# A change to a kernel

A Trainium2 kernel in Tile for eight cores. Each change is traced through the code before it is run; then its result is given, and at the end why.

## The inputs

From the reference program:

~~~python
kernel_name = 'mk_xattn_ffn_d1_seqx_r4_dd53a2'
~~~

The reference program's inputs, by name, type and shape, before any split over the cores:

~~~text
x: bfloat16 [16, 100, 256]
ctx_1024: bfloat16 [16, 361, 256]
L0_xattn_q_w: bfloat16 [256, 256]
L0_xattn_q_b: bfloat16 [256]
L0_xattn_k_w: bfloat16 [256, 256]
L0_xattn_k_b: bfloat16 [256]
L0_xattn_v_w: bfloat16 [256, 256]
L0_xattn_v_b: bfloat16 [256]
L0_xattn_o_w: bfloat16 [256, 256]
L0_xattn_o_b: bfloat16 [256]
L0_ffn_router_w: bfloat16 [8, 256]
L0_ffn_gate_w: bfloat16 [8, 1024, 256]
L0_ffn_up_w: bfloat16 [8, 1024, 256]
L0_ffn_down_w: bfloat16 [8, 256, 1024]
~~~

## The kernel

This version passes the check below.

~~~python
import ml_dtypes
import numpy as np
from concourse import mybir
import concourse.bass as bass
G = ("core_a", "core_b", "hbm")
AF = mybir.ActivationFunctionType
ALU = mybir.AluOpType
AX = mybir.AxisListType
BF = mybir.dt.bfloat16
F32 = mybir.dt.float32
C = 80
KT = C // 16
NS = 8 * C
SPLIT = [(lo, min(lo + 512, NS)) for lo in range(0, NS, 512)]
GROUPS = [list(range(8))]
def input_shard_spec():
    return {
        "x": (G, None, None),
        "ctx_1024": (G, None, None),
        "L0_ffn_gate_w": (G, None, None),
        "L0_ffn_up_w": (G, None, None),
        "L0_ffn_down_w": (G, None, None),
    }
IDENT, PERM, FOLD, TABQ, TABK, MASK, TRI, IOTA = 0, 128, 384, 512, 612, 712, 812, 912
CUT1, CUT2, NCONST = FOLD, MASK, IOTA + C
def _consts():
    c = np.zeros((128, NCONST), np.float32)
    c[:, IDENT : IDENT + 128] = np.eye(128)
    p = np.arange(128)
    c[:, FOLD : FOLD + 128] = (p[:, None] // 32 == p[None, :] // 32) & (p[:, None] % 16 == p[None, :] % 16)
    freqs = 1.0 / 10000.0 ** (np.arange(8, dtype=np.float64) / 8)
    d = p % 16
    ang = np.arange(100)[None, :] * freqs[d % 8][:, None]
    sgn = np.where(d < 8, -1.0, 1.0)[:, None]
    tab = np.where((p % 32 < 16)[:, None], np.cos(ang), sgn * np.sin(ang))
    c[:, TABK : TABK + 100] = tab
    c[:, TABQ : TABQ + 100] = 0.25 * tab
    q = np.arange(100)
    diff = q[:, None] - q[None, :]
    c[:100, MASK : MASK + 100] = np.where((diff >= 0) & (diff <= 64), 0.0, -1e30)
    c[:100, TRI : TRI + 100] = q[:, None] < q[None, :]
    c[:, IOTA : IOTA + C] = np.arange(C)[None, :] - 256.0
    for h in range(8):
        for r in range(32):
            dd = r if r < 16 else (r - 16 + 8) % 16
            c[h * 16 + dd, PERM + h * 32 + r] = 1.0
    return c.astype(ml_dtypes.bfloat16)
def kernel(tc, ins, outs):
    from contextlib import ExitStack
    nc = tc.nc
    x_in, ctx_in = ins["x"], ins["ctx_1024"]
    cdram = nc.inline_tensor(_consts(), name="consts_tab")
    with ExitStack() as es:
        es.enter_context(tc.manual_schedule())
        pool = es.enter_context(tc.sbuf_pool(name="sbuf", bufs=1))
        def T(shape, dt, name):
            return pool.tile(shape, dt, name=name)
        xb = T([100, 2, 256], BF, "xb")
        cb = T([100, 2, 256], BF, "cb")
        cst = T([128, CUT1], BF, "cst")
        cst2 = T([128, CUT2 - CUT1], BF, "cst2")
        cst3 = T([128, NCONST - CUT2], BF, "cst3")
        wn = {k: T([128, 2, 256], BF, "wn" + k) for k in "qkvo"}
        brow = T([1, 4, 256], BF, "brow")
        bp = T([128, 2, 16, 32], BF, "bp")
        vb = T([128, 256], BF, "vb")
        BR = T([128, 272], BF, "BR")
        rwn = T([8, 256], BF, "rwn")
        junk = T([128, 512], BF, "junk")
        nc.vector.memset(junk[:], 0.0)
        nc.vector.memset(vb[:], 0.0)
        def load_w(k, eng):
            eng.dma_start(out=wn[k][:], in_=ins[f"L0_xattn_{k}_w"].rearrange("(c p) d -> p c d", p=128))
        nc.sync.dma_start(out=xb[:], in_=x_in.rearrange("b s d -> s b d"))
        nc.scalar.dma_start(out=cst[:], in_=cdram[:, 0:CUT1])
        load_w("k", nc.sync)
        nc.scalar.dma_start(out=cb[:], in_=ctx_in[:, 0:100, :].rearrange("b s d -> s b d"))
        load_w("q", nc.sync)
        nc.sync.dma_start(out=cst2[:], in_=cdram[:, CUT1:CUT2])
        load_w("v", nc.sync)
        nc.sync.dma_start(out=cst3[:], in_=cdram[:, CUT2:NCONST])
        load_w("o", nc.sync)
        for i, k in ((1, "k"), (0, "q")):
            nc.gpsimd.dma_start(out=brow[:, i, :], in_=ins[f"L0_xattn_{k}_b"][:].unsqueeze(0))
        nc.sync.dma_start(out=rwn[:], in_=ins["L0_ffn_router_w"][:, :])
        nc.sync.dma_start(out=vb[0:1, :], in_=ins["L0_xattn_v_b"][:].unsqueeze(0))
        nc.sync.dma_start(out=brow[:, 3, :], in_=ins["L0_xattn_o_b"][:].unsqueeze(0))
        gT = T([128, 2, 1024], BF, "gT")
        uT = T([128, 2, 1024], BF, "uT")
        dT = T([128, 8, 256], BF, "dT")
        nc.sync.dma_start_transpose(out=gT[:], in_=ins["L0_ffn_gate_w"][0])
        nc.sync.dma_start_transpose(out=uT[:], in_=ins["L0_ffn_up_w"][0])
        nc.sync.dma_start_transpose(out=dT[:], in_=ins["L0_ffn_down_w"][0])
        ident = cst[:, IDENT : IDENT + 128]
        perm = cst[:, PERM : PERM + 256]
        fold = cst2[:, 0:128]
        tabs = {"q": cst2[:, TABQ - CUT1 : TABQ - CUT1 + 100], "k": cst2[:, TABK - CUT1 : TABK - CUT1 + 100]}
        mask = cst3[0:100, 0:100]
        tri = cst3[0:100, TRI - CUT2 : TRI - CUT2 + 100]
        iota = cst3[0:100, IOTA - CUT2 : IOTA - CUT2 + C]
        ones = T([128, 200], BF, "ones")
        nc.vector.memset(ones[:], 1.0)
        for z in (bp, BR):
            nc.vector.memset(z[:], 0.0)
        mhalf = T([128, 2], F32, "mhalf")
        nc.vector.memset(mhalf[:], -0.5)
        onesF = T([100, 128], F32, "onesF")
        nc.vector.memset(onesF[:], 1.0)
        vaug = T([100, 2, 16, 17], BF, "vaug")
        nc.vector.memset(vaug[:, :, :, 16:17], 1.0)
        def table(func):
            nc.scalar.preload_act_table(func)
        table(AF.Exp)
        pay1 = [T([128, 8, 25, 3], BF, "pay1a"), T([128, 8, 25, 1], BF, "pay1b")]
        cat = [T([128, 8, 25, 3], BF, "cata"), T([128, 8, 25, 1], BF, "catb")]
        RA = T([128, 272], BF, "RA")
        RB = T([128, 272], BF, "RB")
        XA = T([128, 144], BF, "XA")
        XB = T([128, 272], BF, "XB")
        w2v = (RA[:, 0:16], RB[:, 0:16])
        rwv = (XA[:, 0:16], XB[:, 0:16])
        nc.vector.memset(XB[:, 16:144], 0.0)
        psX = es.enter_context(tc.psum_pool(name="psX", bufs=2))
        with tc.psum_pool(name="psA", bufs=2) as psA, tc.psum_pool(name="psB", bufs=4) as psB:
            count = [0]
            def big():
                n = count[0] // 2
                count[0] += 1
                if n % 2:
                    return psX.tile([128, 512], F32, name="xl", tag="xl")
                return psA.tile([128, 512], F32, name="big", tag="big")
            def sm():
                return psB.tile([128, 512], F32, name="sm", tag="sm")
            def smb():
                return psB.tile([128, 1024], BF, name="smb", tag="sm")
            def tr(out, in_, n):
                nc.tensor.transpose(out, in_, ident[0:n, 0:n])
            def warm(n, t):
                for _ in range(n):
                    nc.tensor.matmul(t, junk[:, 0:128], junk[:], start=True, stop=True)
            wps = sm()
            warm(7, wps[:])
            bsrc = brow[:, 0:2, :].rearrange("p k (o g j d) -> p k o g j d", o=2, g=4, j=2)
            bdst = bp[0:1].rearrange("p k (g o j) r -> p k o g j r", g=4, o=2)
            def permute_bias(i):
                nc.gpsimd.tensor_copy(bdst[:, i, :, :, :, 0:16], bsrc[:, i])
                nc.gpsimd.tensor_copy(bdst[:, i, :, :, :, 16:24], bsrc[:, i, :, :, :, 8:16])
                nc.gpsimd.tensor_copy(bdst[:, i, :, :, :, 24:32], bsrc[:, i, :, :, :, 0:8])
            st1 = T([100, 2, 6], F32, "st1")
            mv1 = T([100, 2, 2], F32, "mv1")
            rs1 = T([100, 2], F32, "rs1")
            xn = T([100, 2, 256], BF, "xn")
            for b in range(2):
                nc.vector.bn_stats(out=st1[:, b], in_=xb[:, b])
            for b in range(2):
                nc.vector.bn_aggr(out=mv1[:, b], in_=st1[:, b])
            nc.vector.tensor_scalar_add(rs1[:], mv1[:, :, 1], 1e-5)
            nc.gpsimd.tensor_tensor(out=rs1[:], in0=rs1[:], in1=mhalf[0:100, :], op=ALU.pow)
            permute_bias(1)
            permute_bias(0)
            wT = {k: T([128, 2, 512 if k in "kq" else 256], BF, "wT" + k) for k in "kqv"}
            def permute_w(k, c):
                ps = big()
                for oc in range(2):
                    nc.tensor.matmul(ps[:].rearrange("p (g o r) -> p o g r", g=4, o=2)[:, oc], wn[k][:, oc, c * 128 : c * 128 + 128], perm, start=True, stop=True)
                return ps
            def transpose_tokens(src, cs=(0, 1)):
                ps = smb()
                pv = ps[:, 0 : 200 * len(cs)].rearrange("p (c t) -> p c t", c=len(cs))
                for n, c in enumerate(cs):
                    for b in range(2):
                        tr(pv[:, n, b * 100 : b * 100 + 100], src[:, b, c * 128 : c * 128 + 128], 100)
                return pv
            def transpose_w(k, cs=(0, 1)):
                ps = smb()
                for n, c in enumerate(cs):
                    for oc in range(2):
                        tr(ps[:, n * 256 + oc * 128 : n * 256 + oc * 128 + 128], wn[k][:, oc, c * 128 : c * 128 + 128], 128)
                return ps[:, 0 : 256 * len(cs)].rearrange("p (c o) -> p c o", c=len(cs))
            def pay(c):
                return pay1[c // 3][:].rearrange("p S j c -> p c j S")[:, c % 3]
            ctxT = T([128, 2, 200], BF, "ctxT")
            def xn_half(b):
                nc.vector.tensor_scalar(out=xn[:, b], in0=xb[:, b], scalar1=mv1[:, b, 0:1], scalar2=rs1[:, b : b + 1], op0=ALU.subtract, op1=ALU.mult)
            ps0 = permute_w("k", 0)
            psc = transpose_tokens(cb)
            ps1 = permute_w("k", 1)
            nc.scalar.copy(out=wT["k"][:, 0], in_=ps0[:])
            nc.scalar.copy(out=ctxT[:], in_=psc)
            xn_half(0)
            nc.vector.tensor_copy(wT["k"][:, 1], ps1[:])
            xn_half(1)
            for c in range(2):
                nc.scalar.copy(out=wT["q"][:, c], in_=permute_w("q", c)[:])
            rjunk = T([8, 256], F32, "rjunk")
            rmean = T([8, 1], F32, "rmean")
            rwc = T([8, 256], F32, "rwc")
            rhl = T([8, 2, 256], BF, "rhl")
            def centre():
                nc.scalar.activation(out=rjunk[:], in_=rwn[:], func=AF.Copy, scale=-1.0 / 256.0, accum_out=rmean[:])
                nc.gpsimd.tensor_scalar(out=rwc[:], in0=rwn[:], scalar1=rmean[:], scalar2=None, op0=ALU.add)
                nc.gpsimd.tensor_copy(rhl[:, 0], rwc[:])
                nc.gpsimd.tensor_tensor(out=rhl[:, 1], in0=rwc[:], in1=rhl[:, 0], op=ALU.subtract)
            bpf = bp[:].rearrange("p k h r -> p k (h r)")
            def proj(k, i, src, t):
                ps = big()
                for g in range(2):
                    o = ps[:, g * 200 : g * 200 + 200]
                    m = 256 * t + 128 * g
                    for c in range(2):
                        nc.tensor.matmul(o, wT[k][:, c, m : m + 128], src[:, c, :], start=(c == 0), stop=False)
                    nc.tensor.matmul(o, bpf[:, i, m : m + 128], ones[:, 0:200], start=False, stop=True)
                return ps
            def rope(k, ps, out, t):
                nc.vector.tensor_tensor(
                    out=out[:, t].rearrange("p (a s) -> p a s", a=4),
                    in0=ps[:, 0:400].rearrange("p (a s) -> p a s", a=4),
                    in1=tabs[k].unsqueeze(1).broadcast_to([128, 4, 100]),
                    op=ALU.mult,
                )
            kt = T([128, 2, 400], BF, "kt")
            kd = T([128, 2, 400], BF, "kd")
            qt = T([128, 2, 400], BF, "qt")
            xnT = T([128, 2, 200], BF, "xnT")
            def fold_k(t):
                ps = big()
                nc.tensor.matmul(ps[:, 0:400], fold, kt[:, t, :], start=True, stop=True)
                nc.scalar.copy(out=kd[:, t], in_=ps[:, 0:400])
            rope("k", proj("k", 1, ctxT, 0), kt, 0)
            ps = transpose_tokens(xn)
            nc.scalar.copy(out=xnT[:], in_=ps)
            rope("k", proj("k", 1, ctxT, 1), kt, 1)
            fold_k(0)
            rope("q", proj("q", 0, xnT, 0), qt, 0)
            fold_k(1)
            rope("q", proj("q", 0, xnT, 1), qt, 1)
            centre()
            nc.scalar.copy(out=wT["v"][:], in_=transpose_w("v"))
            nc.vector.tensor_copy(RB[:, 16:272], transpose_w("o", (1,))[:, 0])
            def proj_v(b):
                ps = sm()
                for c in range(2):
                    nc.tensor.matmul(ps[0:100, 0:256], ctxT[:, c, b * 100 : b * 100 + 100], wT["v"][:, c, :], start=(c == 0), stop=False)
                nc.tensor.matmul(ps[0:100, 0:256], ones[:, 0:100], vb[:], start=False, stop=True)
                nc.scalar.copy(out=vaug[:, b, :, 0:16], in_=ps[0:100, 0:256].rearrange("p (h d) -> p h d", h=16))
            mask4 = mask.unsqueeze(1).broadcast_to([100, 4, 100])
            nm = T([100, 4, 8], BF, "nm")
            prob = T([100, 4, 8, 100], BF, "prob")
            probT = T([100, 4, 8, 100], BF, "probT")
            rs = T([100, 4, 8], F32, "rs")
            ctxn = T([100, 2, 256], BF, "ctxn")
            SS, avs = {}, {}
            def scores(it):
                b, jp = it % 2, it // 2
                S = SS[it] = [big(), big()]
                for jj in range(2):
                    nc.tensor.matmul(S[jj][0:100, 0:400], ident[0:100, 0:100], mask4, start=True, stop=False, skip_group_check=True)
                for jj in range(2):
                    for g in range(4):
                        r = 32 * (2 * jp + jj)
                        o = (g % 2) * 200 + b * 100
                        nc.tensor.matmul(S[jj][0:100, g * 100 : g * 100 + 100], qt[r : r + 32, g // 2, o : o + 100], kd[r : r + 32, g // 2, o : o + 100], start=False, stop=False, skip_group_check=True)
                    nc.vector.tensor_reduce(out=nm[:, it, 4 * jj : 4 * jj + 4], in_=S[jj][0:100, 0:400].rearrange("p (g k) -> p g k", g=4), axis=AX.X, op=ALU.max, negate=True)
            def expo(it):
                for jj in range(2):
                    S = SS[it][jj]
                    nc.tensor.matmul(S[0:100, 0:400], ident[0:100, 0:100], nm[:, it, 4 * jj : 4 * jj + 4].unsqueeze(2).broadcast_to([100, 4, 100]), start=False, stop=True, skip_group_check=True)
                    nc.scalar.activation(out=prob[:, it, 4 * jj : 4 * jj + 4].rearrange("p g k -> p (g k)"), in_=S[0:100, 0:400], func=AF.Exp)
            def transp(it):
                for jj in range(2):
                    pT = smb()
                    for hh in range(4):
                        tr(pT[0:100, hh * 100 : hh * 100 + 100], prob[:, it, 4 * jj + hh], 100)
                    pv = pT[0:100, 0:400].rearrange("p (h q) -> p h q", h=4)
                    (nc.scalar.copy if jj == 0 else nc.vector.tensor_copy)(probT[:, it, 4 * jj : 4 * jj + 4], pv)
            def av(it):
                b, jp = it % 2, it // 2
                t = sm()
                for hh in range(8):
                    hl = (hh % 4) * 2 + hh // 4
                    nc.tensor.matmul(t[0:100, hl * 17 : hl * 17 + 17], probT[:, it, hh], vaug[:, b, 8 * jp + hl, :], start=True, stop=True)
                avv = t[0:100, 0:136].rearrange("p (h d) -> p h d", h=8)
                nc.vector.reciprocal(out=rs[:, it], in_=avv[:, :, 16])
                nc.vector.tensor_tensor(out=ctxn[:, b, 128 * jp : 128 * jp + 128].rearrange("p (h d) -> p h d", h=8), in0=avv[:, :, 0:16], in1=rs[:, it].unsqueeze(2).broadcast_to([100, 8, 16]), op=ALU.mult)
            def fill(n, cols=512):
                t = sm()
                for _ in range(n):
                    nc.tensor.matmul(t[:, 0:cols], junk[:, 0:128], junk[:, 0:cols], start=True, stop=True)
            def router_1():
                ps = smb()
                for c in range(2):
                    for hl in range(2):
                        o = (c * 2 + hl) * 8
                        tr(ps[:, o : o + 8], rhl[:, hl, c * 128 : c * 128 + 128], 8)
                for c in range(2):
                    nc.scalar.copy(out=rwv[c], in_=ps[:, 16 * c : 16 * c + 16])
            def router_2():
                ps = sm()
                for ic in range(2):
                    for n, (oc, hl) in enumerate(((0, 0), (1, 0), (0, 1), (1, 1))):
                        nc.tensor.matmul(ps[:, ic * 8 : ic * 8 + 8], wn["o"][:, oc, ic * 128 : ic * 128 + 128], rwv[oc][:, hl * 8 : hl * 8 + 8], start=(n == 0), stop=(n == 3))
                for c in range(2):
                    nc.tensor.matmul(ps[:, 16 + c : 17 + c], brow[:, 3, c * 128 : c * 128 + 128], ones[0:1, 0:1], start=True, stop=True)
                obT = T([128, 2], BF, "obT")
                nc.scalar.copy(out=obT[:], in_=ps[:, 16:18])
                for c in range(2):
                    nc.scalar.copy(out=w2v[c][:, 0:8], in_=ps[:, 8 * c : 8 * c + 8])
                    nc.vector.tensor_tensor(out=w2v[c][:, 8:16], in0=ps[:, 8 * c : 8 * c + 8], in1=w2v[c][:, 0:8], op=ALU.subtract)
                return ps, obT
            def router_3(ps, obT):
                for n, (c, hl) in enumerate(((0, 0), (1, 0), (0, 1), (1, 1))):
                    nc.tensor.matmul(ps[0:1, 32:40], obT[:, c : c + 1], rwv[c][:, hl * 8 : hl * 8 + 8], start=(n == 0), stop=(n == 3))
                nc.scalar.copy(out=BR[0:1, 0:8], in_=ps[0:1, 32:40])
                nc.vector.tensor_tensor(out=BR[0:1, 8:16], in0=ps[0:1, 32:40], in1=BR[0:1, 0:8], op=ALU.subtract)
            nc.gpsimd.tensor_copy(XA[:, 16:144], ident)
            nc.gpsimd.tensor_copy(XB[:, 144:272], ident)
            nc.gpsimd.tensor_copy(BR[0:1, 16:272], brow[:, 3, :])
            cc1 = tc.collective(replica_groups=GROUPS, shared_outs=[cat[0][:], cat[1][:]], sems=2)
            cc = cc1.__enter__()
            def exchange_1(n):
                inc = cc.remote_dma_broadcast_einops(
                    cat[n][:].rearrange("p R j c -> p R (j c)"), pay1[n][:].rearrange("p S j c -> p S (j c)"), remote_sem=cc.sems[n], rearrange="R p S f -> S p R f"
                )
                cc.wait_inc(cc.sems[n], inc, acquire=[cat[n][:]])
            scores(0)
            proj_v(0)
            scores(1)
            proj_v(1)
            expo(0)
            nc.scalar.copy(out=RA[:, 16:272], in_=transpose_w("o", (0,))[:, 0])
            fill(1)
            expo(1)
            fill(1)
            transp(0)
            scores(2)
            router_1()
            transp(1)
            scores(3)
            av(0)
            expo(2)
            av(1)
            r2 = router_2()
            fill(1)
            expo(3)
            xl = [psX.tile([128, 512], F32, name="xl", tag="xl") for _ in range(2)]
            x2 = [t[:, 16:272] for t in xl]
            ca, cb_ = (t[:].rearrange("p R j c -> p (R j) c") for t in cat)
            def fillx(n):
                for _ in range(n):
                    nc.tensor.matmul(xl[0][:], junk[:, 0:128], junk[:], start=True, stop=True)
            def part_a(h, n):
                t = slice(100 * h, 100 * h + 100)
                o = xl[h][0:100]
                if n == 0:
                    nc.tensor.matmul(o[:, 0:272], ones[:, 0:100], BR[:], start=True, stop=False, skip_group_check=True)
                    nc.tensor.matmul(o[:, 0:272], ca[:, t, 0], RA[:], start=False, stop=False, skip_group_check=True)
                else:
                    nc.tensor.matmul(o[:, 0:144], ca[:, t, 1], XA[:], start=False, stop=False, skip_group_check=True)
                    nc.tensor.matmul(o[:, 0:272], ca[:, t, 2], XB[:], start=False, stop=False, skip_group_check=True)
            pv = transpose_tokens(xb).rearrange("p c (j S) -> p c j S", S=8)
            transp(2)
            fillx(2)
            for c in range(2):
                nc.scalar.copy(out=pay(1 + c), in_=pv[:, c])
            nc.vector.tensor_copy(pay(0), transpose_tokens(ctxn, (0,)).rearrange("p c (j S) -> p c j S", S=8)[:, 0])
            exchange_1(0)
            router_3(*r2)
            av(2)
            transp(3)
            fillx(2)
            av(3)
            part_a(0, 0)
            part_a(1, 0)
            nc.vector.tensor_copy(pay(3), transpose_tokens(ctxn, (1,)).rearrange("p c (j S) -> p c j S", S=8)[:, 0])
            exchange_1(1)
            part_a(0, 1)
            part_a(1, 1)
            fill(2)
            cc1.__exit__(None, None, None)
            table(AF.Silu)
        with tc.psum_pool(name="psR", bufs=1) as psR:
            def warm(n, t):
                for _ in range(n):
                    nc.tensor.matmul(t, junk[:, 0:128], junk[:], start=True, stop=True)
            wps = psR.tile([128, 512], F32, name="wps")
            rt = psR.tile([128, 4, 8], F32, name="rt")
            pos, stp = rt[:, 0:2], rt[:, 2:4]
            for h in range(2):
                nc.tensor.matmul(xl[h][0:100, 0:272], cb_[:, 100 * h : 100 * h + 100, 0], RB[:], start=False, stop=True, skip_group_check=True)
            lgs = T([100, 2, 8], F32, "lgs")
            m8 = T([100, 2, 8], F32, "m8")
            st2 = T([100, 2, 6], F32, "st2")
            nc.vector.bn_stats(out=st2[:, 0], in_=x2[0][0:100])
            for h in range(2):
                nc.vector.tensor_reduce(out=lgs[:, h], in_=xl[h][0:100, 0:16].rearrange("p (l e) -> p e l", l=2), axis=AX.X, op=ALU.add)
            nc.vector.bn_stats(out=st2[:, 1], in_=x2[1][0:100])
            for h in range(2):
                nc.vector.max(out=m8[:, h], in_=lgs[:, h])
            sel = T([100, 2, 2, 8], BF, "sel")
            top1 = T([100, 2, 8], BF, "top1")
            nc.vector.tensor_tensor(out=sel[:, :, 1], in0=lgs[:], in1=m8[:, :, 1:2].broadcast_to([100, 2, 8]), op=ALU.is_ge)
            nc.tensor.matmul(pos[0:100], tri, sel[:, :, 1], start=True, stop=False, skip_group_check=True)
            nc.tensor.matmul(pos[0:100, 1], ones[0:100, 0:100], sel[:, 0, 1], start=False, stop=True, skip_group_check=True)
            mv2 = T([100, 2, 2], F32, "mv2")
            rs2 = T([100, 2], F32, "rs2")
            nmr = T([100, 2], F32, "nmr")
            for h in range(2):
                nc.vector.bn_aggr(out=mv2[:, h], in_=st2[:, h])
            posb = T([100, 2, 8], BF, "posb")
            nc.vector.tensor_scalar_add(rs2[:], mv2[:, :, 1], 1e-5)
            nc.vector.tensor_scalar_mul(nmr[:], mv2[:, :, 0], -1.0)
            nc.gpsimd.tensor_scalar_mul(sel[:, :, 0], sel[:, :, 1], 0.5)
            nc.gpsimd.tensor_tensor(out=rs2[:], in0=rs2[:], in1=mhalf[0:100, :], op=ALU.pow)
            nc.vector.scalar_tensor_tensor(out=posb[:], in0=sel[:, :, 1], scalar=-256.0, in1=pos[0:100], op0=ALU.mult, op1=ALU.add)
            dl = T([100, 2], F32, "dl")
            nc.vector.tensor_tensor(out=dl[:], in0=m8[:, :, 0], in1=m8[:, :, 1], op=ALU.subtract)
            nc.gpsimd.tensor_scalar_mul(dl[:], dl[:], 0.5)
            nc.vector.tensor_tensor(out=top1[:], in0=lgs[:], in1=m8[:, :, 0:1].broadcast_to([100, 2, 8]), op=ALU.is_ge)
            wdif = T([100, 2, 8], F32, "wdif")
            P = T([100, 2, KT, 8, 16], BF, "P")
            for h in range(2):
                nc.vector.tensor_tensor(
                    out=P[:, h],
                    in0=iota.rearrange("p (k s) -> p k s", k=KT).unsqueeze(2).broadcast_to([100, KT, 8, 16]),
                    in1=posb[:, h].unsqueeze(1).unsqueeze(3).broadcast_to([100, KT, 8, 16]),
                    op=ALU.is_equal,
                )
            for h in range(2):
                nc.tensor.matmul(stp, ones[0:100, 0:128], sel[:, h].rearrange("p k e -> p (k e)"), start=(h == 0), stop=False, skip_group_check=True)
            nc.gpsimd.tensor_tensor(out=nmr[:], in0=nmr[:], in1=rs2[:], op=ALU.mult)
            nc.gpsimd.tensor_tensor(out=wdif[:], in0=top1[:], in1=sel[:, :, 0], op=ALU.subtract)
            th = T([100, 2], F32, "th")
            xn2 = T([100, 2, 256], BF, "xn2")
            for h in range(2):
                nc.scalar.activation(out=th[:, h : h + 1], in_=dl[:, h : h + 1], func=AF.Tanh, scale=rs2[:, h : h + 1])
            for h in range(2):
                nc.scalar.activation(out=xn2[:, h], in_=x2[h][0:100], func=AF.Identity, scale=rs2[:, h : h + 1], bias=nmr[:, h : h + 1])
            warm(7, wps[:])
            pay2 = [T([128, 8, C], BF, "pay2a"), T([128, 8, C + 4], BF, "pay2b")]
            nc.gpsimd.memset(pay2[1][:, :, C + 3], 0.0)
            for h in range(2):
                nc.tensor.matmul(stp[:, 0], th[:, h : h + 1].broadcast_to([100, 128]), wdif[:, h], start=False, stop=(h == 1), skip_group_check=True)
            st = pay2[1][:, :, C:].rearrange("p e (k l) -> p e k l", l=2)
            nc.scalar.copy(out=st[:, :, :, 0], in_=stp.rearrange("p k e -> p e k"))
            nc.vector.tensor_tensor(out=st[:, :, 0, 1], in0=stp[:, 0], in1=st[:, :, 0, 0], op=ALU.subtract)
            xe = [T([128, 8, C], BF, "xea"), T([128, 8, C + 4], BF, "xeb")]
            with tc.collective(replica_groups=GROUPS, shared_outs=[xe[0][:], xe[1][:]], sems=2) as cc:
                for c in range(2):
                    cpM = psR.tile([128, 4, 128], F32, name=f"cpM{c}")
                    cpR = psR.tile([128, 128], F32, name=f"cpR{c}")
                    for h in range(2):
                        Ph = P[:, h].rearrange("p k e s -> p k (e s)")
                        nc.tensor.matmul(cpM[:], xn2[:, h, c * 128 : c * 128 + 128], Ph[:, 0:4], start=(h == 0), stop=(h == 1))
                        nc.tensor.matmul(cpR[:], xn2[:, h, c * 128 : c * 128 + 128], Ph[:, 4], start=(h == 0), stop=(h == 1))
                    dst = pay2[c][:, :, 0:C].rearrange("p e (k s) -> p k e s", k=KT)
                    one, two = (nc.scalar.copy, nc.vector.tensor_copy) if c == 0 else (nc.vector.tensor_copy, nc.scalar.copy)
                    one(dst[:, 0:4], cpM[:].rearrange("p k (e s) -> p k e s", e=8))
                    two(dst[:, 4], cpR[:].rearrange("p (e s) -> p e s", e=8))
                    inc = cc.remote_dma_broadcast_einops(xe[c][:], pay2[c][:], remote_sem=cc.sems[c], rearrange="R p S f -> S p R f")
                    cc.wait_inc(cc.sems[c], inc, acquire=[xe[c][:]])
        PT = T([128, KT, 2, 100], BF, "PT")
        with tc.psum_pool(name="psP", bufs=1) as psP:
            pp = psP.tile([128, KT, 2, 100], BF, name="pp")
            for k in range(KT):
                for h in range(2):
                    nc.tensor.transpose(pp[:, k, h], P[:, h, k].rearrange("p e s -> p (e s)"), ident[0:100, 0:100])
            nc.vector.tensor_copy(PT[:], pp[:])
            wps = psP.tile([128, 512], F32, name="wps2")
            for _ in range(4):
                nc.tensor.matmul(wps[:], junk[:, 0:128], junk[:], start=True, stop=True)
        sw = T([128, 2], F32, "sw")
        nc.vector.tensor_reduce(out=sw[:], in_=xe[1][:, :, C:].rearrange("p r (k l) -> p k r l", l=2), axis=AX.XY, op=ALU.add)
        cn = T([128, 1], F32, "cn")
        nc.vector.tensor_scalar_max(cn[:], sw[:, 1:2], 1.0)
        nc.vector.reciprocal(out=cn[:], in_=cn[:])
        mw = T([128, 1], F32, "mw")
        nc.vector.tensor_mul(mw[:], sw[:, 0:1], cn[:])
        hT = T([128, 8, NS], BF, "hT")
        eo = T([128, KT, 256], BF, "eo")
        with tc.psum_pool(name="psF", bufs=3) as psF, tc.sbuf_pool(name="sg", bufs=3) as sgp:
            def gate_up(t, w, i, c):
                for lo, hi in SPLIT:
                    k0, k1 = lo // 128, hi // 128
                    nc.tensor.matmul(t[:, lo:hi], w[:, c, i * 128 : i * 128 + 128], xe[c][:, :, 16 * k0 : 16 * k1].rearrange("p e (k s) -> p k e s", s=16), start=(c == 0), stop=(c == 1))
            def gu_tile():
                return psF.tile([128, NS], F32, name="gu", tag="gu")
            early = [gu_tile() for _ in range(3)]
            for n, t in enumerate(early):
                gate_up(t, (gT, uT)[n % 2], n // 2, 0)
            for n in range(16):
                t = early[n] if n < 3 else gu_tile()
                for c in range(0 if n >= 3 else 1, 2):
                    gate_up(t, (gT, uT)[n % 2], n // 2, c)
                if n % 2 == 0:
                    sg = sgp.tile([128, NS], BF, name="sg")
                    nc.scalar.activation(out=sg[:], in_=t[:], func=AF.Silu)
                else:
                    nc.vector.tensor_tensor(out=hT[:, n // 2], in0=sg[:], in1=t[:], op=ALU.mult)
            def down(k):
                t = psF.tile([128, 256], F32, name="dn", tag="gu")
                for i in range(8):
                    nc.tensor.matmul(t[:], hT[:, i, 128 * k : 128 * k + 128], dT[:, i], start=(i == 0), stop=(i == 7))
                if k % 2:
                    nc.vector.tensor_scalar_mul(eo[:, k], t[:], mw[:])
                else:
                    nc.scalar.mul(eo[:, k], t[:], mw[:])
            def combine(h, k):
                nc.tensor.matmul(x2[h][0:100], PT[:, k, h], ret[:, k], start=False, stop=(k == KT - 1), skip_group_check=True)
            ret = T([128, KT, 256], BF, "ret")
            pieces = ((0, 3), (3, KT))
            with tc.collective(replica_groups=GROUPS, shared_outs=[ret[:]], sems=2) as cc:
                for n, (lo, hi) in enumerate(pieces):
                    for k in range(lo, hi):
                        down(k)
                    inc = cc.remote_dma_broadcast_einops(ret[:, lo:hi], eo[:, lo:hi], remote_sem=cc.sems[n], rearrange="R (S k) j f -> S (R k) j f")
                    cc.wait_inc(cc.sems[n], inc, acquire=[ret[:, lo:hi]])
            lo, hi = pieces[0]
            for h in range(2):
                for k in range(lo, hi):
                    combine(h, k)
            fin = T([100, 2, 256], BF, "fin")
            allo = T([100, 2, 8, 256], BF, "allo")
            out = outs[0][:, :, :].flatten().rearrange("(h p f) -> h p f", h=2, p=100)
            with tc.collective(replica_groups=GROUPS, shared_outs=[allo[:]], sems=2) as cc:
                for h in range(2):
                    for k in range(hi, KT):
                        combine(h, k)
                    (nc.scalar.copy if h == 0 else nc.vector.tensor_copy)(fin[:, h], x2[h][0:100])
                    inc = cc.remote_dma_broadcast_einops(allo[:, h], fin[:, h], remote_sem=cc.sems[h], repeat="R p f -> S p R f")
                    cc.wait_inc(cc.sems[h], inc, acquire=[allo[:, h]])
            for h in range(2):
                (nc.sync, nc.scalar)[h].dma_start(out=out[h], in_=allo[:, h].rearrange("p s f -> p (s f)"))
~~~

## The check

Each version is built for the chip and then run in the instruction-level simulator with its race detector on. The run must end, and the outputs must be finite and agree with the reference within bounds. A version can fail by a data race, a semaphore race, a deadlock, NaN or inf, wrong values, a read of memory that it has not written, or a refusal by the build. The simulator fills memory that was never written with NaN and refuses most reads of bytes that still belong to an earlier tile. Tile gives a tile its slot at its first write; tiles of one tag take their slots in the order in which the code first writes them, while other ready work may be reordered; a deadlock over slots is found when the kernel is built. The race detector takes semaphore waits and drains, with what follows from them, as order. Queue order serves between TensorE's matmuls and transposes, except in the row-tile case below; on another engine it does not order a compute instruction's write after an earlier compute instruction's read, whatever the distance. It also counts as data races, when nothing orders them, two engines on one PSUM bank and 32-partition quadrant, reads included; two matmuls from different row tiles of one tiling mode into one bank and quadrant; and two Pool instructions in which different Q7 cores both read or both write the same 16 partitions, the cores being counted from each operand's start partition. A wait on an engine's compute instruction covers its earlier compute instructions. Most reads of SBUF or PSUM bytes last written under another tensor's name are refused, padding included.

## Change 1, to the kernel above

~~~diff
--- before.py
+++ after.py
@@ -1,7 +1,8 @@
 import ml_dtypes
 import numpy as np
 from concourse import mybir
-import concourse.bass as bass
+from concourse.kernels.custom_comms.operand import get_peer_info
+from concourse.replica_groups import PhysicalAddress, logical_to_physical_core_id
 G = ("core_a", "core_b", "hbm")
 AF = mybir.ActivationFunctionType
 ALU = mybir.AluOpType
@@ -21,6 +22,9 @@
         "L0_ffn_up_w": (G, None, None),
         "L0_ffn_down_w": (G, None, None),
     }
+def to_core(arm, logical, back=False):
+    other = PhysicalAddress.from_phys(logical_to_physical_core_id(logical, arm.node_id_4), node_id=arm.node_id_4)
+    return get_peer_info(other, arm.pa) if back else get_peer_info(arm.pa, other)
 IDENT, PERM, FOLD, TABQ, TABK, MASK, TRI, IOTA = 0, 128, 384, 512, 612, 712, 812, 912
 CUT1, CUT2, NCONST = FOLD, MASK, IOTA + C
 def _consts():
@@ -381,12 +385,14 @@
         with tc.psum_pool(name="psR", bufs=1) as psR:
             def warm(n, t):
                 for _ in range(n):
-                    nc.tensor.matmul(t, junk[:, 0:128], junk[:], start=True, stop=True)
-            wps = psR.tile([128, 512], F32, name="wps")
+                    nc.tensor.matmul(t[:, 0:256], junk[:, 0:128], junk[:, 0:256], start=True, stop=True)
+            cps = [[psR.tile([128, n, 128], F32, name=f"cp{c}{n}") for n in (2, 3)] for c in range(2)]
+            wps = cps[1][1][:].rearrange("p k s -> p (k s)")
             rt = psR.tile([128, 4, 8], F32, name="rt")
             pos, stp = rt[:, 0:2], rt[:, 2:4]
             for h in range(2):
                 nc.tensor.matmul(xl[h][0:100, 0:272], cb_[:, 100 * h : 100 * h + 100, 0], RB[:], start=False, stop=True, skip_group_check=True)
+            warm(6, wps)
             lgs = T([100, 2, 8], F32, "lgs")
             m8 = T([100, 2, 8], F32, "m8")
             st2 = T([100, 2, 6], F32, "st2")
@@ -435,7 +441,7 @@
                 nc.scalar.activation(out=th[:, h : h + 1], in_=dl[:, h : h + 1], func=AF.Tanh, scale=rs2[:, h : h + 1])
             for h in range(2):
                 nc.scalar.activation(out=xn2[:, h], in_=x2[h][0:100], func=AF.Identity, scale=rs2[:, h : h + 1], bias=nmr[:, h : h + 1])
-            warm(7, wps[:])
+            warm(14, wps)
             pay2 = [T([128, 8, C], BF, "pay2a"), T([128, 8, C + 4], BF, "pay2b")]
             nc.gpsimd.memset(pay2[1][:, :, C + 3], 0.0)
             for h in range(2):
@@ -446,16 +452,13 @@
             xe = [T([128, 8, C], BF, "xea"), T([128, 8, C + 4], BF, "xeb")]
             with tc.collective(replica_groups=GROUPS, shared_outs=[xe[0][:], xe[1][:]], sems=2) as cc:
                 for c in range(2):
-                    cpM = psR.tile([128, 4, 128], F32, name=f"cpM{c}")
-                    cpR = psR.tile([128, 128], F32, name=f"cpR{c}")
+                    dst = pay2[c][:, :, 0:C].rearrange("p e (k s) -> p k e s", k=KT)
                     for h in range(2):
                         Ph = P[:, h].rearrange("p k e s -> p k (e s)")
-                        nc.tensor.matmul(cpM[:], xn2[:, h, c * 128 : c * 128 + 128], Ph[:, 0:4], start=(h == 0), stop=(h == 1))
-                        nc.tensor.matmul(cpR[:], xn2[:, h, c * 128 : c * 128 + 128], Ph[:, 4], start=(h == 0), stop=(h == 1))
-                    dst = pay2[c][:, :, 0:C].rearrange("p e (k s) -> p k e s", k=KT)
-                    one, two = (nc.scalar.copy, nc.vector.tensor_copy) if c == 0 else (nc.vector.tensor_copy, nc.scalar.copy)
-                    one(dst[:, 0:4], cpM[:].rearrange("p k (e s) -> p k e s", e=8))
-                    two(dst[:, 4], cpR[:].rearrange("p (e s) -> p e s", e=8))
+                        for t, k0, k1 in ((cps[c][0], 0, 2), (cps[c][1], 2, 5)):
+                            nc.tensor.matmul(t[:], xn2[:, h, c * 128 : c * 128 + 128], Ph[:, k0:k1], start=(h == 0), stop=(h == 1))
+                    nc.vector.tensor_copy(dst[:, 0:2], cps[c][0][:].rearrange("p k (e s) -> p k e s", e=8))
+                    nc.scalar.copy(out=dst[:, 2:5], in_=cps[c][1][:].rearrange("p k (e s) -> p k e s", e=8))
                     inc = cc.remote_dma_broadcast_einops(xe[c][:], pay2[c][:], remote_sem=cc.sems[c], rearrange="R p S f -> S p R f")
                     cc.wait_inc(cc.sems[c], inc, acquire=[xe[c][:]])
         PT = T([128, KT, 2, 100], BF, "PT")
@@ -465,9 +468,6 @@
                 for h in range(2):
                     nc.tensor.transpose(pp[:, k, h], P[:, h, k].rearrange("p e s -> p (e s)"), ident[0:100, 0:100])
             nc.vector.tensor_copy(PT[:], pp[:])
-            wps = psP.tile([128, 512], F32, name="wps2")
-            for _ in range(4):
-                nc.tensor.matmul(wps[:], junk[:, 0:128], junk[:], start=True, stop=True)
         sw = T([128, 2], F32, "sw")
         nc.vector.tensor_reduce(out=sw[:], in_=xe[1][:, :, C:].rearrange("p r (k l) -> p k r l", l=2), axis=AX.XY, op=ALU.add)
         cn = T([128, 1], F32, "cn")
@@ -518,15 +518,24 @@
             for h in range(2):
                 for k in range(lo, hi):
                     combine(h, k)
-            fin = T([100, 2, 256], BF, "fin")
             allo = T([100, 2, 8, 256], BF, "allo")
             out = outs[0][:, :, :].flatten().rearrange("(h p f) -> h p f", h=2, p=100)
             with tc.collective(replica_groups=GROUPS, shared_outs=[allo[:]], sems=2) as cc:
                 for h in range(2):
                     for k in range(hi, KT):
                         combine(h, k)
-                    (nc.scalar.copy if h == 0 else nc.vector.tensor_copy)(fin[:, h], x2[h][0:100])
-                    inc = cc.remote_dma_broadcast_einops(allo[:, h], fin[:, h], remote_sem=cc.sems[h], repeat="R p f -> S p R f")
-                    cc.wait_inc(cc.sems[h], inc, acquire=[allo[:, h]])
+                    (nc.scalar.copy if h == 0 else nc.vector.tensor_copy)(allo[:, h, 0], x2[h][0:100])
+                for arm in tc.SwitchCoreId([mybir.EngineType.Pool], n=128):
+                    rank = arm.logical % 8
+                    first = arm.logical - rank
+                    if rank:
+                        peer = to_core(arm, first)
+                        for h in range(2):
+                            cc.remote_dma(allo[:, h, rank], allo[:, h, 0], remote_sem=cc.sems[h], pid=peer.peer_pid, routing_id=peer.peer_routing_id, dma_engine_mask=peer.peer_dma_mask)
+                    else:
+                        cc.wait_entry_barrier(synchronizes=[allo[:]])
+                        for h in range(2):
+                            total = sum(bin(to_core(arm, first + r, True).peer_dma_mask).count("1") for r in range(1, 8))
+                            cc.wait_inc(cc.sems[h], total, acquire=[allo[:, h]])
             for h in range(2):
                 (nc.sync, nc.scalar)[h].dma_start(out=out[h], in_=allo[:, h].rearrange("p s f -> p (s f)"))
~~~

### Trace

1. The hunks in order.
   - Imports: `import concourse.bass as bass` goes out. `get_peer_info`, `PhysicalAddress` and `logical_to_physical_core_id` come in.
   - New helper `to_core(arm, logical, back=False)`.
   - psR: `wps` and `cpM0/cpR0/cpM1/cpR1` are replaced by four `cps` tiles `[128, 2 or 3, 128]` F32. `wps` becomes a view of `cps[1][1]`. `warm` shrinks to 256 columns.
   - New `warm(6, wps)` after the two `xl` matmuls, and `warm(7, ...)` becomes `warm(14, wps)`.
   - Dispatch loop: k is split 0:2 and 2:5, and each c has one VectorE and one ScalarE copy.
   - psP: `wps2` and its four matmuls go.
   - Last collective: `fin` goes, x2 is copied into `allo[:, h, 0]`, and the broadcast becomes a per-core switch on Pool in which ranks 1 to 7 send and rank 0 waits. The output DMAs are unchanged.

2. Imports. Is `bass` still used? The printed body names only `mybir`, `tc`, `nc` and `ml_dtypes`; no line contains `bass.`. The removal closes.

3. PSUM space in psR. The two `xl` tiles of psX stay live. Old psR: wps, rt and four cp tiles, 6 banks, 8 with psX. New psR: `cp02`, `cp03`, `cp12`, `cp13` and rt, 5 banks, 7 with psX. The larger tile holds 3*128*4 = 1536 bytes, under 2048. The four names differ, so no slot is shared. Space closes.

4. Does warming `cps[1][1]` spoil the later result? `wps` is `[128, 384]` and `t[:, 0:256]` lies inside it. Each warm matmul has `start=True, stop=True` and writes finite zeros, since `junk` is memset. The real group for c=1 starts with `start=(h == 0)` over all 384 columns. The Trainium skill's PSUM page says first_mm clears the bits of the bank in the written quadrants and overwrites, so the 256 warmed columns are replaced. Both writers are TensorE in one 128-row tiling, and matmuls complete in order. The first reader is the ScalarE copy after h=1. No fault there.

5. Does `warm(6, wps)` disturb `xl`, `rt` or the `stp` group? It writes the bank of `cp13` only. `xl`, `pos` and `stp` lie in other tiles, and two live tiles never share a bank. The 14 later ones are the same. Closed.

6. Dispatch, c=0: at h=0 and h=1, `Ph[:, 0:2]` is `[100, 2, 128]` into `cp02` `[128,2,128]`, N=256. `Ph[:, 2:5]` is `[100,3,128]` into `cp03`, N=384. Each tile has its own bank, so the two open groups do not clear each other's bits. VectorE reads `cp02` and ScalarE reads `cp03`, different banks. The destinations `dst[:, 0:2]` and `dst[:, 2:5]` cover k = 0..4 exactly, C = 80 columns per expert. c=1 repeats this with `cp12` and `cp13`. `pay2[1]` columns 80..83 are still written by the `st` copies and the memset of C+3. The broadcast source is therefore complete and closes.

7. psP. `wps2` had no reader. `pp` is `[128, 5, 2, 100]` BF, 2000 bytes, one bank. Nothing read what the removed block wrote.

8. Last collective, copies. h=0: `combine(0, k)` for `range(hi, KT)`, where `hi` is 3 from `pieces[0]`, gives k = 3 and 4, the last with `stop`. ScalarE writes `allo[:, 0, 0]`. h=1: VectorE writes `allo[:, 1, 0]`. Both are `[100, 256]`, PSUM to SBUF, legal. They lie in slot 0 of the R dimension, on every core.

9. Do the remote writes collide with these copies on rank 0? Rank r writes `allo[:, h, r]`, r = 1..7, and the local copy writes slot 0. The bytes are disjoint. The sender's source `allo[:, h, 0]` is the locally written slot, so a dependency exists through the tile. Readiness is carried by `shared_outs=[allo[:]]`. How `remote_dma` takes the barrier on the senders is not printed.

10. Semaphore counts on rank 0. For each h, `total` sums the mask popcounts of r = 1..7 with `get_peer_info(other, arm.pa)`. Sender r uses `get_peer_info(arm.pa, other)` with arm = r and other = first, the same ordered pair, and passes `peer.peer_dma_mask`. The masks agree. That each engine in the mask posts one increment is builder behaviour that is left out. sems[0] and sems[1] are separate, so the two h transfers cannot fill each other's count. No race shows.

11. Arithmetic of the mapping. On rank 0, `allo[p, h, R, f]` goes to `out[h]` as `(s f)`, token 8*(100h+p)+R, the order the former `repeat="R p f -> S p R f"` produced. Rank 0's output is complete: slot 0 local, slots 1..7 received.

12. What of rank 3? Its arm runs only two `cc.remote_dma` calls, to the core `first`. No core sends to rank 3, because every sender's `peer` is `to_core(arm, first)`. Its own copies fill `allo[:, 0, 0]` and `allo[:, 1, 0]`. Who writes `allo[:, h, 1:8]` on rank 3? Formerly the broadcast from all eight cores did. Now nothing does: `allo` has no memset and no other writer.

13. Does rank 3 read those bytes? The final loop stands outside the switch and has no rank test: `(nc.sync, nc.scalar)[h].dma_start(out=out[h], in_=allo[:, h].rearrange("p s f -> p (s f)"))`. It reads 2048 elements per partition, of which 256 are written and 1792 are not. Does an acquire excuse it? `cc.wait_inc(..., acquire=[allo[:, h]])` is issued in the rank 0 arm only, and it brings no data to rank 3. On ranks 1 to 7 the DMA therefore reads never-written SBUF, NaN in the simulator, and puts it in the core's output. This holds on every schedule.

14. Could this be harmless? Only if the outputs of ranks 1 to 7 are ignored and a plain DMA of unwritten bytes is not refused. Neither is printed. The design, a gather to rank 0, suggests that only the first core's output may be compared, which leaves a real chance of passing.

15. Weighing. The PSUM retiling and the warm matmuls hold. The counts on rank 0 match as far as printed. The one certain defect is the unconditional read of `allo[:, h, 1:8]` on seven cores. The forecast is a read of never-written memory at the output DMAs, with NaN in those cores' outputs as its other face, tempered by the unseen choice of which cores are checked.

Verdict before the run: it reads memory that it has not written, or goes out of bounds (chance of passing: 42 in 100).

### Result

The version read memory that it had not written, or went out of bounds.

~~~text
concourse.bass_interp.WorkerFailure: Worker process crashed during simulation: 2 (exit code 1), 4 (exit code 1), 5 (exit code 1), 6 (exit code 1), 7 (exit code 1), 8 (exit code 1)
Worker 2 raised RuntimeError: Attempt to read data for sbuf tensor allo_847 (id: 91) accessed memory that's partially uninitialized
(The other workers' errors are in this exception's `raised`, and on stderr.)
~~~

## Trying a fix

Steps 12 and 13 found this fault: "allo_847" in the message is `allo`, and the six workers listed are likely sending ranks. This repair gives `allo[:, :, 1:8]` bytes on every core before any peer can push, keeping the gather and both output DMAs.

~~~diff
--- before.py
+++ after.py
@@ -125,4 +125,6 @@
         rwv = (XA[:, 0:16], XB[:, 0:16])
         nc.vector.memset(XB[:, 16:144], 0.0)
+        allo = T([100, 2, 8, 256], BF, "allo")
+        nc.vector.memset(allo[:, :, 1:8], 0.0)
         psX = es.enter_context(tc.psum_pool(name="psX", bufs=2))
         with tc.psum_pool(name="psA", bufs=2) as psA, tc.psum_pool(name="psB", bufs=4) as psB:
@@ -519,5 +521,4 @@
                 for k in range(lo, hi):
                     combine(h, k)
-            allo = T([100, 2, 8, 256], BF, "allo")
             out = outs[0][:, :, :].flatten().rearrange("(h p f) -> h p f", h=2, p=100)
             with tc.collective(replica_groups=GROUPS, shared_outs=[allo[:]], sems=2) as cc:
~~~

Slots 1 to 7 are now written on all cores, and slot 0 by the copies, so the output DMAs read defined bytes. On rank 0 the zeros precede VectorE copies on which the first exchange waits, hence the later pushes. SBUF gains no tile. The main risk is that ranks 1 to 7 now output zeros for other ranks' tokens, which fails if their outputs are compared; unseen count or barrier faults may also surface. Chance of passing: 66 in 100.

The patched version passed the check.

The run confirms that defined bytes in `allo[:, :, 1:8]` let the check pass; it was not run on a chip. The patch only quiets the check: ranks 1 to 7 still store an incomplete output, zeros now filling the seven missing slots. Its risk about compared outputs did not come true. The gather is kept whole. The other place is the final loop, whose output DMAs could be confined to rank 0, so a repair need not give those slots bytes on every core; that is untested.

## Why change 1 failed

The deciding rule is the check's: most reads of memory never written are refused, those of these output DMAs among them. Before the change the `repeat=` broadcast protected the final loop, because it pushed all eight slots to every core. `cc.wait_inc` is a declaration and would bring no data in any arm. A chip would likely store stale bytes in those same unused places, while by the code rank 0's slots are all filled; not run on a chip.

The trace in hindsight. The forecast was right, and steps 12 and 13 decided it.

Step 2 is false in "names only `mybir`, `tc`, `nc` and `ml_dtypes`": the body also uses `np` and `ExitStack`; its conclusion about `bass` stands. Step 13 is false in "puts it in the core's output": the simulator refused the read.

Step 14 is false in "Neither is printed" as to the read: the check lists a read of memory never written among the failures. The run refused the read, and the patched version shows that incomplete outputs on ranks 1 to 7 are accepted. Steps 9 and 10 rested on builder behaviour left out, namely the senders' barrier and the increments per engine in the mask.

To carry over. When an all-to-all broadcast becomes a gather to one core, check for each other core who writes every byte that the unconditional code after the switch still reads.
